# A change to a kernel

A Trainium2 kernel in Tile for eight cores. Each change is traced through the code before it is run; then its result is given, and at the end why.

## The inputs

From the reference program:

~~~python
kernel_name = 'mk_decoder_preln_d1_seqx_r8_bb8fcf'
~~~

The reference program's inputs, by name, type and shape, before any split over the cores:

~~~text
x: bfloat16 [4, 256, 256]
ctx_2048: bfloat16 [4, 256, 256]
L0_attn_Wq: bfloat16 [256, 2048]
L0_attn_Wk: bfloat16 [256, 512]
L0_attn_Wv: bfloat16 [256, 512]
L0_attn_Wo: bfloat16 [2048, 256]
L0_attn_gq: bfloat16 [128]
L0_attn_gk: bfloat16 [128]
L0_xattn_Wq: bfloat16 [256, 256]
L0_xattn_bq: bfloat16 [256]
L0_xattn_Wkv: bfloat16 [256, 512]
L0_xattn_bkv: bfloat16 [512]
L0_xattn_Wp: bfloat16 [256, 256]
L0_xattn_bp: bfloat16 [256]
L0_ffn_w1: bfloat16 [682, 256]
L0_ffn_w3: bfloat16 [682, 256]
L0_ffn_w2: bfloat16 [256, 682]
~~~

## The kernel

This version passes the check below. Lines that stand in the diff are not repeated here, as marked.

~~~python
import math
from concourse import bass, mybir
F32 = mybir.dt.float32
BF = mybir.dt.bfloat16
F16 = mybir.dt.float16
ALU = mybir.AluOpType
# ... lines 7 to 12 stand in the diff
        "ctx_2048": (("core_a", "core_b"), "hbm", None),
    }
def kernel(tc, ins, outs):
    nc = tc.nc
    V, S, G, T, SY = nc.vector, nc.scalar, nc.gpsimd, nc.tensor, nc.sync
    groups = [list(range(8))]
    pid = nc.partition_id()
    own = (pid % 2) * 128
# ... lines 21 to 214 stand in the diff
                S.activation(out=pr[:, hh, :], in_=pS[:, 256 * hh:256 * hh + 256], func=ACTF.Exp,
                             scale=qrs[:, h:h + 1], bias=nb[:, h:h + 1], accum_out=sums[:, h:h + 1])
            V.reciprocal(out=rsum[:, sl], in_=sums[:, sl])
            for hh in range(4):
# ... lines 219 to 251 stand in the diff
        V.tensor_tensor(out=osc[:], in0=hsw[:], in1=sw[:, 1:2], op=ALU.mult)
# ... lines 253 to 409 stand in the diff
        with tc.collective(replica_groups=groups, shared_outs=[every[:]], sems=1) as cc:
            (recv,) = cc.sems
            cc.remote_dma_broadcast_einops(every[:], y[:], remote_sem=recv, repeat="R p f -> S p R f")
            cc.wait_inc(recv, 16, acquire=[every[:]])
        SY.dma_start(out=outs[0][:, :, :].rearrange("b (t p) d -> p (b t) d", p=128), in_=every[:])
~~~

## The check

Each version is built for the chip and then run in the instruction-level simulator with its race detector on. The run must end, and the outputs must be finite and agree with the reference within bounds. A version can fail by a data race, a semaphore race, a deadlock, NaN or inf, wrong values, a read of memory that it has not written, or a refusal by the build. The simulator fills memory that was never written with NaN and refuses most reads of bytes that still belong to an earlier tile. Tile gives a tile its slot at its first write; tiles of one tag take their slots in the order in which the code first writes them, while other ready work may be reordered; a deadlock over slots is found when the kernel is built. The race detector takes semaphore waits and drains, with what follows from them, as order. Queue order serves between TensorE's matmuls and transposes, except in the row-tile case below; on another engine it does not order a compute instruction's write after an earlier compute instruction's read, whatever the distance. It also counts as data races, when nothing orders them, two engines on one PSUM bank and 32-partition quadrant, reads included; two matmuls from different row tiles of one tiling mode into one bank and quadrant; and two Pool instructions in which different Q7 cores both read or both write the same 16 partitions, the cores being counted from each operand's start partition. A wait on an engine's compute instruction covers its earlier compute instructions. Most reads of SBUF or PSUM bytes last written under another tensor's name are refused, padding included.

## Change 1, to the kernel above

~~~diff
--- before.py
+++ after.py
@@ -7,6 +7,7 @@
 ACTF = mybir.ActivationFunctionType
 AX = mybir.AxisListType
 MAGIC = 12582912.0
+NW = 682 * 256
 def input_shard_spec():
     return {
         "x": (("core_a", "core_b"), None, None),
@@ -21,194 +22,209 @@
     with (
         tc.sbuf_pool(name="cst", bufs=1) as cst,
         tc.sbuf_pool(name="wk", bufs=2) as wk,
-        tc.psum_pool(name="ps1", bufs=2) as ps1,
-        tc.psum_pool(name="ps2", bufs=3) as ps2,
+        tc.psum_pool(name="psa", bufs=2) as psa,
+        tc.psum_pool(name="psb", bufs=3) as psb,
+        tc.psum_pool(name="psc", bufs=1) as psc,
     ):
-        def P1(dt=F32):
-            n = 512 if dt == F32 else 1024
-            return ps1.tile([128, n], dt, name="p1", tag="p1")
-        def P2():
-            return ps2.tile([128, 1024], F32, name="p2", tag="p2")
+        def PA():
+            return psa.tile([128, 1024], F32, name="pa", tag="pa")
+        def PB(dt=F32):
+            return psb.tile([128, 512 if dt == F32 else 1024], dt, name="pb", tag="pb")
+        def PC():
+            return psc.tile([128, 512], F32, name="pc", tag="pc")
+        S.preload_act_table_set("natural_log_exp_and_others")
+        ones = cst.tile([128, 128], BF, name="ones")
+        V.memset(ones[:], 1.0)
+        ident = cst.tile([128, 128], BF, name="ident")
+        G.affine_select(out=ident[:], in_=ones[:], pattern=[[-1, 128]], compare_op=ALU.is_equal,
+                        fill=0.0, base=0, channel_multiplier=1)
         def load(eng, name, shape, src, dt=BF):
             t = cst.tile(shape, dt, name=name)
             eng.dma_start(out=t[:], in_=src)
             return t
         x_sb = load(SY, "x_sb", [128, 2, 256], ins["x"][0].rearrange("(t p) d -> p t d", p=128))
         ctx_sb = load(S, "ctx_sb", [128, 256], ins["ctx_2048"][0])
+        wk_sb = load(SY, "wk_sb", [128, 2, 512], ins["L0_attn_Wk"].rearrange("(k p) n -> p k n", p=128))
         wkv_x = load(S, "wkv_x", [128, 2, 512], ins["L0_xattn_Wkv"].rearrange("(k p) n -> p k n", p=128))
-        wk_sb = load(SY, "wk_sb", [128, 2, 512], ins["L0_attn_Wk"].rearrange("(k p) n -> p k n", p=128))
-        wv_sb = load(SY, "wv_sb", [128, 2, 512], ins["L0_attn_Wv"].rearrange("(k p) n -> p k n", p=128))
-        wq_sb = load(SY, "wq_sb", [128, 2, 2048], ins["L0_attn_Wq"].rearrange("(k p) n -> p k n", p=128))
-        brow = cst.tile([128, 1024], BF, name="brow")
-        G.memset(brow[:], 0.0)
-        G.dma_start(out=brow[0:1, 0:512], in_=ins["L0_xattn_bkv"][None, :])
-        G.dma_start(out=brow[0:1, 512:768], in_=ins["L0_xattn_bq"][None, :])
-        G.dma_start(out=brow[0:1, 768:1024], in_=ins["L0_xattn_bp"][None, :])
+        wq_d = ins["L0_attn_Wq"].rearrange("(k p) n -> p k n", p=128)
+        wq_g = []
+        for g in range(4):
+            wq_g.append(load(SY, f"wq{g}", [128, 2, 512], wq_d[:, :, 512 * g:512 * g + 512]))
+        brow = cst.tile([1, 1024], BF, name="brow")
+        S.dma_start(out=brow[0:1, 0:512], in_=ins["L0_xattn_bkv"][None, :])
         gq = load(S, "gq", [128, 1], ins["L0_attn_gq"][:, None])
         gk = load(S, "gk", [128, 1], ins["L0_attn_gk"][:, None])
+        wv_sb = load(S, "wv_sb", [128, 2, 512], ins["L0_attn_Wv"].rearrange("(k p) n -> p k n", p=128))
+        wsh = cst.tile([64, 3, 341], BF, name="wsh")
+        names = ("L0_ffn_w1", "L0_ffn_w3", "L0_ffn_w2")
+        for i, nm in enumerate(names):
+            SY.dma_start(out=wsh[:, i, :],
+                         in_=ins[nm][:, :].flatten().rearrange("(p f) -> p f", f=341)[bass.ds(pid * 64, 64), :])
         x_own = load(SY, "x_own", [128, 256], ins["x"][0, bass.ds(own, 128), :])
         wo_sb = load(SY, "wo_sb", [128, 16, 256], ins["L0_attn_Wo"].rearrange("(h p) n -> p h n", p=128))
+        SY.dma_start(out=brow[0:1, 512:768], in_=ins["L0_xattn_bq"][None, :])
+        SY.dma_start(out=brow[0:1, 768:1024], in_=ins["L0_xattn_bp"][None, :])
         xwq = load(SY, "xwq", [128, 2, 256], ins["L0_xattn_Wq"].rearrange("(k p) n -> p k n", p=128))
-        xwp = load(SY, "xwp", [128, 2, 256], ins["L0_xattn_Wp"].rearrange("(k p) n -> p k n", p=128))
         wraw = cst.tile([128, 3, 1536], BF, name="wraw")
-        G.memset(wraw[:], 0.0)
-        for i, nm in enumerate(("L0_ffn_w1", "L0_ffn_w3")):
+        w2v = wraw[:, 2, :].rearrange("p (k n) -> p k n", k=2)
+        V.memset(wraw[:, 0:2, 1280:1536], 0.0)
+        V.memset(w2v[:, :, 682:768], 0.0)
+        for i, nm in enumerate(names[:2]):
             SY.dma_start(out=wraw[:, i, 0:1280].rearrange("p (b d) -> p b d", b=5),
                          in_=ins[nm][0:640].rearrange("(b p) d -> p b d", p=128))
             SY.dma_start(out=wraw[0:42, i, 1280:1536], in_=ins[nm][640:682])
-        w2v = wraw[:, 2, :].rearrange("p (k n) -> p k n", k=2)
         SY.dma_start(out=w2v[:, :, 0:682], in_=ins["L0_ffn_w2"].rearrange("(k p) n -> p k n", p=128))
-        ones = cst.tile([128, 128], BF, name="ones")
-        V.memset(ones[:], 1.0)
-        ones_f = cst.tile([128, 128], F32, name="ones_f")
-        V.memset(ones_f[:], 1.0)
-        ones_h = cst.tile([128, 1], F16, name="ones_h")
-        V.memset(ones_h[:], 1.0)
-        neg_h = cst.tile([128, 128], F16, name="neg_h")
-        V.memset(neg_h[:], -1024.0)
-        ident = cst.tile([128, 128], BF, name="ident")
-        G.affine_select(out=ident[:], in_=ones[:], pattern=[[-1, 128]], compare_op=ALU.is_equal,
-                        fill=0.0, base=0, channel_multiplier=1)
+        xwp = load(SY, "xwp", [128, 2, 256], ins["L0_xattn_Wp"].rearrange("(k p) n -> p k n", p=128))
         maskf = cst.tile([128, 384], BF, name="maskf")
         G.memset(maskf[:], 0.0)
         G.affine_select(out=maskf[:], in_=maskf[:], pattern=[[-1, 384]], compare_op=ALU.is_ge,
                         fill=-1.0e30, base=128, channel_multiplier=1)
-        bdm = cst.tile([128, 4, 128], BF, name="bdm")
-        V.memset(bdm[:], 0.0)
-        for j in range(4):
-            V.memset(bdm[32 * j:32 * j + 32, j, :], 1.0)
-        gqk = cst.tile([128, 1], F32, name="gqk")
-        V.tensor_tensor(out=gqk[:], in0=gq[:], in1=gk[:], op=ALU.mult)
-        epss = cst.tile([128, 3], F32, name="epss")
+        kpad = cst.tile([128, 16, 32], BF, name="kpad")
+        G.memset(kpad[:].rearrange("p a b -> p (a b)").bitcast(F32), 0.0)
+        G.memset(kpad[:, :, 16:19], 1.0)
+        mine = cst.tile([128, 778], BF, name="mine")
+        mstat = mine[:, 768:778].bitcast(F32)
+        V.memset(mstat, 0.0)
+        ident_h = cst.tile([128, 128], F16, name="ident_h")
+        G.tensor_copy(out=ident_h[:], in_=ident[:])
+        qbt = cst.tile([128, 4, 640], BF, name="qbt")
+        G.memset(qbt[:].rearrange("p a b -> p (a b)").bitcast(F32), 0.0)
+        qslot = qbt[:].rearrange("p g (j c) -> p g j c", c=160)
+        quarter = cst.tile([1, 128], BF, name="quarter")
+        V.memset(quarter[:], 0.25)
+        ones_f = cst.tile([128, 128], F32, name="ones_f")
+        G.memset(ones_f[:], 1.0)
+        ones_h = cst.tile([128, 1], F16, name="ones_h")
+        V.memset(ones_h[:], 1.0)
+        neg_h = cst.tile([128, 128], F16, name="neg_h")
+        G.memset(neg_h[:], -1024.0)
+        gqks = cst.tile([128, 1], F32, name="gqks")
+        V.scalar_tensor_tensor(out=gqks[:], in0=gq[:], scalar=math.sqrt(128.0), in1=gk[:],
+                               op0=ALU.mult, op1=ALU.mult)
+        epss = cst.tile([128, 2], F32, name="epss")
         V.memset(epss[:, 0:1], 1e-5)
         V.memset(epss[:, 1:2], 128e-6)
-        V.memset(epss[:, 2:3], math.log(255.0))
-        def rsqrt(out, in_, which, scale=1.0):
-            S.activation(out=out, in_=in_, func=ACTF.Ln, bias=epss[:, which:which + 1], scale=scale)
+        def rsqrt(out, in_, which):
+            S.activation(out=out, in_=in_, func=ACTF.Ln, bias=epss[:, which:which + 1])
             S.activation(out=out, in_=out, func=ACTF.Exp, scale=-0.5)
-        def layernorm(xin, out_bf, sfx):
+        def layernorm(xin, out_bf, pool):
             st = wk.tile([128, 6], F32, name="lnst")
             mv = wk.tile([128, 2], F32, name="lnmv")
             rs = wk.tile([128, 1], F32, name="lnrs")
             V.bn_stats(out=st[:], in_=xin)
             V.bn_aggr(out=mv[:], in_=st[:])
-            rsqrt(rs[:], mv[:, 1:2], 0)
+            if pool:
+                G.tensor_scalar(out=rs[:], in0=mv[:, 1:2], scalar1=1e-5, scalar2=-0.5, op0=ALU.add, op1=ALU.pow)
+            else:
+                rsqrt(rs[:], mv[:, 1:2], 0)
             V.tensor_scalar(out=out_bf, in0=xin, scalar1=mv[:, 0:1], scalar2=rs[:],
                             op0=ALU.subtract, op1=ALU.mult)
-        pt = P1(BF)
-        for k in range(2):
-            T.transpose(pt[:, 128 * k:128 * k + 128], ctx_sb[:, 128 * k:128 * k + 128], ident[:])
-        ctxT = cst.tile([128, 2, 128], BF, name="ctxT")
-        V.tensor_copy(out=ctxT[:].rearrange("p a b -> p (a b)"), in_=pt[:, 0:256])
-        pkv = P1()
-        for k in range(2):
-            T.matmul(pkv[:], ctxT[:, k, :], wkv_x[:, k, :], start=(k == 0), stop=False)
-        T.matmul(pkv[:], ones[:], brow[:, 0:512], start=False, stop=True)
-        def quant16(src, dst, pre):
+        xnT = cst.tile([128, 2, 256], BF, name="xnT")
+        for t in range(2):
+            xn = wk.tile([128, 256], BF, name="xn")
+            layernorm(x_sb[:, t, :], xn[:], False)
+            pt = PB(BF)
+            for k in range(2):
+                T.transpose(pt[:, 128 * k:128 * k + 128], xn[:, 128 * k:128 * k + 128], ident[:])
+            V.tensor_copy(out=xnT[:, :, 128 * t:128 * t + 128],
+                          in_=pt[:, 0:256].rearrange("p (a b) -> p a b", a=2))
+        pk = PA()
+        kT = cst.tile([128, 4, 256], BF, name="kT")
+        for hf in range(2):
+            o = slice(512 * hf, 512 * hf + 512)
+            for g in (2 * hf, 2 * hf + 1):
+                for k in range(2):
+                    T.matmul(pk[:, 256 * g:256 * g + 256], wk_sb[:, k, 128 * g:128 * g + 128], xnT[:, k, :],
+                             start=(k == 0), stop=(k == 1))
+            ksq = wk.tile([128, 512], BF, name="ksq")
+            S.activation(out=ksq[:], in_=pk[:, o], func=ACTF.Square)
+            ks = PB()
+            T.matmul(ks[:], ones[:], ksq[:], start=True, stop=True)
+            krs = wk.tile([128, 512], F32, name="krs")
+            rsqrt(krs[:], ks[:], 1)
+            V.scalar_tensor_tensor(out=kT[:, 2 * hf:2 * hf + 2, :].rearrange("p a b -> p (a b)"), in0=pk[:, o],
+                                   scalar=gqks[:], in1=krs[:], op0=ALU.mult, op1=ALU.mult)
+        qT = cst.tile([128, 16, 128], BF, name="qT")
+        qsq = cst.tile([128, 16, 128], BF, name="qsq")
+        pss = PC()
+        for g in range(4):
+            pq = PB()
+            for hh in range(4):
+                for k in range(2):
+                    T.matmul(pq[:, 128 * hh:128 * hh + 128], wq_g[g][:, k, 128 * hh:128 * hh + 128],
+                             xnT[:, k, bass.ds(own, 128)], start=(k == 0), stop=(k == 1))
+            S.copy(out=qT[:, 4 * g:4 * g + 4, :].rearrange("p a b -> p (a b)"), in_=pq[:])
+            V.tensor_tensor(out=qsq[:, 4 * g:4 * g + 4, :], in0=qT[:, 4 * g:4 * g + 4, :],
+                            in1=qT[:, 4 * g:4 * g + 4, :], op=ALU.mult)
+            for h in range(4 * g, 4 * g + 4):
+                T.matmul(pss[:, h:h + 1], qsq[:, h, :], ones[:, 0:1], start=True, stop=True)
+        qrs = cst.tile([128, 16], F32, name="qrs")
+        rsqrt(qrs[:], pss[:, 0:16], 1)
+        v_sb = cst.tile([128, 2, 512], BF, name="v_sb")
+        pv = PA()
+        for t in range(2):
+            for k in range(2):
+                T.matmul(pv[:, 512 * t:512 * t + 512], xnT[:, k, 128 * t:128 * t + 128], wv_sb[:, k, :],
+                         start=(k == 0), stop=(k == 1))
+            S.copy(out=v_sb[:, t, :], in_=pv[:, 512 * t:512 * t + 512])
+        def quant16(src, dst):
             am = wk.tile([128, 16], F32, name="q_am")
             sc = wk.tile([128, 16], F32, name="q_sc")
             rc = wk.tile([128, 16], F32, name="q_rc")
             t = wk.tile([128, 16, 16], F32, name="q_t")
             V.tensor_reduce(out=am[:], in_=src, axis=AX.X, op=ALU.max, apply_absolute_value=True)
-            V.tensor_scalar(out=sc[:], in0=am[:], scalar1=pre / 127.0, scalar2=1e-8,
-                            op0=ALU.mult, op1=ALU.max)
+            V.tensor_scalar(out=sc[:], in0=am[:], scalar1=1.0 / 127.0, scalar2=1e-8, op0=ALU.mult, op1=ALU.max)
             V.reciprocal(out=rc[:], in_=sc[:])
-            if pre != 1.0:
-                V.tensor_scalar(out=rc[:], in0=rc[:], scalar1=pre, scalar2=None, op0=ALU.mult)
             V.tensor_tensor(out=t[:], in0=src, in1=rc[:].unsqueeze(2).to_broadcast([128, 16, 16]), op=ALU.mult)
             V.tensor_scalar(out=t[:], in0=t[:], scalar1=MAGIC, scalar2=-MAGIC, op0=ALU.add, op1=ALU.add)
-            V.tensor_tensor(out=dst, in0=t[:], in1=sc[:].unsqueeze(2).to_broadcast([128, 16, 16]), op=ALU.mult)
-        kpad = cst.tile([128, 16, 32], BF, name="kpad")
-        G.memset(kpad[:], 0.0)
-        G.memset(kpad[:, :, 16:19], 1.0)
-        quant16(pkv[:, 0:256].rearrange("p (h c) -> p h c", c=16), kpad[:, :, 0:16], 1.0)
+            return t, sc
+        pt = PB(BF)
+        for k in range(2):
+            T.transpose(pt[:, 128 * k:128 * k + 128], ctx_sb[:, 128 * k:128 * k + 128], ident[:])
+        ctxT = cst.tile([128, 2, 128], BF, name="ctxT")
+        V.tensor_copy(out=ctxT[:].rearrange("p a b -> p (a b)"), in_=pt[:, 0:256])
+        pkv = PB()
+        for k in range(2):
+            T.matmul(pkv[:], ctxT[:, k, :], wkv_x[:, k, :], start=(k == 0), stop=False)
+        T.matmul(pkv[:], ones[0:1, :], brow[0:1, 0:512], start=False, stop=True)
         vraw = wk.tile([128, 256], BF, name="vraw")
         S.copy(out=vraw[:], in_=pkv[:, 256:512])
-        mine = cst.tile([128, 768], BF, name="mine")
-        pt = P1(BF)
+        t16, s16 = quant16(pkv[:, 0:256].rearrange("p (h c) -> p h c", c=16), None)
+        V.tensor_tensor(out=kpad[:, :, 0:16], in0=t16[:], in1=s16[:].unsqueeze(2).to_broadcast([128, 16, 16]),
+                        op=ALU.mult)
+        pt = PB(BF)
         kflat = kpad[:].rearrange("p h c -> p (h c)")
+        for k in range(2):
+            T.transpose(pt[:, 512 + 128 * k:640 + 128 * k], vraw[:, 128 * k:128 * k + 128], ident[:])
         for g in range(4):
             T.transpose(pt[:, 128 * g:128 * g + 128], kflat[:, 128 * g:128 * g + 128], ident[:])
-        for k in range(2):
-            T.transpose(pt[:, 512 + 128 * k:640 + 128 * k], vraw[:, 128 * k:128 * k + 128], ident[:])
-        V.tensor_copy(out=mine[:], in_=pt[:, 0:768])
-        allkv = cst.tile([128, 8, 768], BF, name="allkv")
+        V.tensor_copy(out=mine[:, 0:768], in_=pt[:, 0:768])
+        V.tensor_reduce(out=mstat[:, 0:2], in_=mine[:, 512:768].rearrange("p (k t) -> p k t", k=2), axis=AX.X,
+                        op=ALU.max, apply_absolute_value=True)
+        V.tensor_reduce(out=mstat[0:64, 2:5], in_=wsh[:], axis=AX.X, op=ALU.add, apply_absolute_value=True)
+        allkv = cst.tile([128, 8, 778], BF, name="allkv")
         with tc.collective(replica_groups=groups, shared_outs=[allkv[:]], sems=1) as cc:
             (recv,) = cc.sems
             cc.remote_dma_broadcast_einops(allkv[:], mine[:], remote_sem=recv, repeat="R p f -> S p R f")
             cc.wait_inc(recv, 16, acquire=[allkv[:]])
-        xnT = cst.tile([128, 2, 256], BF, name="xnT")
-        for t in range(2):
-            xn = wk.tile([128, 256], BF, name="xn")
-            layernorm(x_sb[:, t, :], xn[:], t)
-            pt = P1(BF)
-            for k in range(2):
-                T.transpose(pt[:, 128 * k:128 * k + 128], xn[:, 128 * k:128 * k + 128], ident[:])
-            V.tensor_copy(out=xnT[:, :, 128 * t:128 * t + 128],
-                          in_=pt[:, 0:256].rearrange("p (a b) -> p a b", a=2))
-        v_sb = cst.tile([128, 2, 512], BF, name="v_sb")
-        pk = P2()
-        for t in range(2):
-            for k in range(2):
-                T.matmul(pk[:, 512 * t:512 * t + 512], xnT[:, k, 128 * t:128 * t + 128], wk_sb[:, k, :],
-                         start=(k == 0), stop=(k == 1))
-        pv = P2()
-        for t in range(2):
-            for k in range(2):
-                T.matmul(pv[:, 512 * t:512 * t + 512], xnT[:, k, 128 * t:128 * t + 128], wv_sb[:, k, :],
-                         start=(k == 0), stop=(k == 1))
-        ksq = cst.tile([128, 1024], F32, name="ksq")
-        S.activation(out=ksq[:], in_=pk[:], func=ACTF.Square)
-        kss = cst.tile([128, 8], F32, name="kss")
-        V.tensor_reduce(out=kss[:], in_=ksq[:].rearrange("p (a b) -> p a b", b=128), axis=AX.X, op=ALU.add)
-        krs = cst.tile([128, 8], F32, name="krs")
-        rsqrt(krs[:], kss[:], 1)
-        kn = cst.tile([128, 8, 128], BF, name="kn")
-        V.tensor_tensor(out=kn[:], in0=pk[:].rearrange("p (a b) -> p a b", b=128),
-                        in1=krs[:].unsqueeze(2).to_broadcast([128, 8, 128]), op=ALU.mult)
-        S.copy(out=v_sb[:].rearrange("p a b -> p (a b)"), in_=pv[:])
-        gqks = cst.tile([128, 1], F32, name="gqks")
-        V.tensor_scalar(out=gqks[:], in0=gqk[:], scalar1=math.sqrt(128.0), scalar2=None, op0=ALU.mult)
-        pt = P1(BF)
-        for t in range(2):
-            for g in range(4):
-                o = g * 256 + t * 128
-                T.transpose(pt[:, o:o + 128], kn[:, 4 * t + g, :], ident[:])
-        kT = cst.tile([128, 4, 256], BF, name="kT")
-        V.tensor_scalar(out=kT[:].rearrange("p a b -> p (a b)"), in0=pt[:], scalar1=gqks[:], scalar2=None,
-                        op0=ALU.mult)
-        qT = cst.tile([128, 16, 128], BF, name="qT")
-        qsq = cst.tile([128, 16, 128], BF, name="qsq")
-        pss = P1()
-        for g in range(4):
-            pq = P1()
-            for hh in range(4):
-                h = 4 * g + hh
-                for k in range(2):
-                    T.matmul(pq[:, 128 * hh:128 * hh + 128], wq_sb[:, k, 128 * h:128 * h + 128],
-                             xnT[:, k, bass.ds(own, 128)], start=(k == 0), stop=(k == 1))
-            S.copy(out=qT[:, 4 * g:4 * g + 4, :].rearrange("p a b -> p (a b)"), in_=pq[:])
-            V.tensor_tensor(out=qsq[:, 4 * g:4 * g + 4, :], in0=qT[:, 4 * g:4 * g + 4, :],
-                            in1=qT[:, 4 * g:4 * g + 4, :], op=ALU.mult)
-        for h in range(16):
-            T.matmul(pss[:, h:h + 1], qsq[:, h, :], ones[:, 0:1], start=True, stop=True)
-        qrs = cst.tile([128, 16], F32, name="qrs")
-        rsqrt(qrs[:], pss[:, 0:16], 1)
+        stat = allkv[:, :, 768:778].bitcast(F32)
         mx = cst.tile([128, 16], F32, name="mx")
         nb = cst.tile([128, 16], F32, name="nb")
         sums = cst.tile([128, 16], F32, name="sums")
         rsum = cst.tile([128, 16], F32, name="rsum")
         aoT = cst.tile([128, 16, 128], BF, name="aoT")
+        pw = PC()
+        T.matmul(pw[:, 0:256], ident[:], x_own[:], start=True, stop=False, skip_group_check=True)
         for g in range(4):
             sl = slice(4 * g, 4 * g + 4)
-            pS = P2()
+            pS = PA()
             for hh in range(4):
                 o = pS[:, 256 * hh:256 * hh + 256]
                 T.matmul(o, qT[:, 4 * g + hh, :], kT[:, g, :], start=True, stop=False)
                 T.matmul(o, ident[:], maskf[:, bass.ds(128 - own, 256)], start=False, stop=True)
-            V.tensor_reduce(out=mx[:, sl], in_=pS[:].rearrange("p (a b) -> p a b", b=256), axis=AX.X, op=ALU.max)
+            V.tensor_reduce(out=mx[:, sl], in_=pS[:].rearrange("p (a b) -> p a b", b=256), axis=AX.X, op=ALU.max,
+                            negate=True)
             V.tensor_tensor(out=nb[:, sl], in0=mx[:, sl], in1=qrs[:, sl], op=ALU.mult)
-            V.tensor_scalar(out=nb[:, sl], in0=nb[:, sl], scalar1=-1.0, scalar2=None, op0=ALU.mult)
             pr = wk.tile([128, 4, 256], BF, name="pr")
             for hh in range(4):
                 h = 4 * g + hh
@@ -219,33 +235,142 @@
                 h = 4 * g + hh
                 V.tensor_scalar(out=pr[:, hh, :], in0=pr[:, hh, :], scalar1=rsum[:, h:h + 1], scalar2=None,
                                 op0=ALU.mult)
-            ptr = P1(BF)
+            ptr = PB(BF)
             for t in range(2):
                 for hh in range(4):
                     o = t * 512 + hh * 128
                     T.transpose(ptr[:, o:o + 128], pr[:, hh, 128 * t:128 * t + 128], ident[:])
             prT = wk.tile([128, 2, 512], BF, name="prT")
             V.tensor_copy(out=prT[:].rearrange("p a b -> p (a b)"), in_=ptr[:])
-            po = P1()
+            po = PB()
             for t in range(2):
                 T.matmul(po[:], v_sb[:, t, 128 * g:128 * g + 128], prT[:, t, :], start=(t == 0), stop=(t == 1))
             S.copy(out=aoT[:, sl, :].rearrange("p a b -> p (a b)"), in_=po[:])
-        pw = P1()
-        for h in range(16):
-            T.matmul(pw[:, 0:256], aoT[:, h, :], wo_sb[:, h, :], start=(h == 0), stop=(h == 15))
+            for h in range(4 * g, 4 * g + 4):
+                T.matmul(pw[:, 0:256], aoT[:, h, :], wo_sb[:, h, :], start=False, stop=(h == 15),
+                         skip_group_check=True)
         x1 = cst.tile([128, 256], F32, name="x1")
-        V.tensor_tensor(out=x1[:], in0=pw[:, 0:256], in1=x_own[:], op=ALU.add)
-        asum = cst.tile([128, 3], F32, name="asum")
-        for i in range(3):
-            junk = wk.tile([128, 1536], BF, name="junk")
-            S.activation(out=junk[:], in_=wraw[:, i, :], func=ACTF.Abs, accum_out=asum[:, i:i + 1])
-        pa = P1()
-        T.matmul(pa[:, 0:3], ones_f[:], asum[:], start=True, stop=True)
+        S.copy(out=x1[:], in_=pw[:, 0:256])
+        def norm_T(xin, sfx, pre):
+            xn = wk.tile([128, 256], BF, name="xn")
+            layernorm(xin, xn[:], True)
+            pt = PB(BF)
+            for k in range(2):
+                T.transpose(pt[:, 128 * k:128 * k + 128], xn[:, 128 * k:128 * k + 128], ident[:])
+            o = cst.tile([128, 2, 128], BF, name="nT" + sfx)
+            V.tensor_scalar(out=o[:].rearrange("p a b -> p (a b)"), in0=pt[:, 0:256], scalar1=pre, scalar2=None,
+                            op0=ALU.mult)
+            return o
+        x1T = norm_T(pw[:, 0:256], "c", 0.25)
+        pq = PB()
+        for k in range(2):
+            T.matmul(pq[:, 0:256], x1T[:, k, :], xwq[:, k, :], start=(k == 0), stop=False)
+        T.matmul(pq[:, 0:256], quarter[0:1, :], brow[0:1, 512:768], start=False, stop=True)
+        t16, s16 = quant16(pq[:, 0:256].rearrange("p (h c) -> p h c", c=16), None)
+        V.tensor_tensor(out=qslot[:, :, :, 0:16], in0=t16[:].rearrange("p (g j) c -> p g j c", j=4),
+                        in1=s16[:].rearrange("p (g j) -> p g j", j=4).unsqueeze(3).to_broadcast([128, 4, 4, 16]),
+                        op=ALU.mult)
+        q1 = []
+        for hf in range(2):
+            pt = PB(BF)
+            for b in range(8):
+                g, j = 2 * hf + b // 4, b % 4
+                T.transpose(pt[:, 128 * b:128 * b + 128], qbt[:, g, 128 * j:128 * j + 128], ident[:])
+            t = cst.tile([128, 2, 4, 128], BF, name=f"q1{hf}")
+            tf = t[:].rearrange("p a b c -> p (a b c)")
+            if hf == 0:
+                V.tensor_copy(out=tf, in_=pt[:])
+            else:
+                S.copy(out=tf, in_=pt[:])
+            q1.append(t)
+        kx = allkv[:, :, 0:512].rearrange("p r (g t) -> p g r t", g=4)
+        vmx = cst.tile([128, 2], F32, name="vmx")
+        V.tensor_reduce(out=vmx[:], in_=stat[:, :, 0:2].rearrange("p r k -> p k r"), axis=AX.X, op=ALU.max)
+        vs = cst.tile([128, 2], F32, name="vs")
+        V.tensor_scalar(out=vs[:], in0=vmx[:], scalar1=1.0 / 127.0, scalar2=1e-8, op0=ALU.mult, op1=ALU.max)
+        vr = cst.tile([128, 2], F32, name="vr")
+        V.reciprocal(out=vr[:], in_=vs[:])
+        vT = allkv[:, :, 512:768].rearrange("p r (k t) -> p k r t", k=2)
+        vq = cst.tile([128, 2, 8, 128], F16, name="vq")
+        for k in range(2):
+            G.tensor_scalar(out=vq[:, k], in0=vT[:, k], scalar1=vr[:, k:k + 1], scalar2=1536.0,
+                            op0=ALU.mult, op1=ALU.add)
+        vi = cst.tile([128, 8, 256], F16, name="vi")
+        for hb in range(2):
+            pt = PB(F16)
+            for b in range(4):
+                for k in range(2):
+                    T.transpose(pt[:, 256 * b + 128 * k:256 * b + 128 * k + 128], vq[:, k, 4 * hb + b, :],
+                                ident_h[:])
+            V.tensor_scalar(out=vi[:, 4 * hb:4 * hb + 4, :].rearrange("p a b -> p (a b)"), in0=pt[:],
+                            scalar1=-1536.0, scalar2=None, op0=ALU.add)
+        cm = cst.tile([128, 16], F32, name="cm")
+        co = cst.tile([128, 16, 16], BF, name="co")
+        acc = PC()
+        LN255 = math.log(255.0)
+        for g in range(4):
+            sl = slice(4 * g, 4 * g + 4)
+            for j in range(4):
+                pS = PA()
+                for nb_ in range(2):
+                    T.matmul(pS[:, 512 * nb_:512 * nb_ + 512], q1[g // 2][:, g % 2, j, :],
+                             kx[:, g, 4 * nb_:4 * nb_ + 4, :], start=True, stop=True)
+                V.tensor_reduce(out=cm[:, 4 * g + j:4 * g + j + 1], in_=pS[:], axis=AX.X, op=ALU.max, negate=True)
+            r1 = wk.tile([128, 4], F32, name="r1")
+            V.tensor_scalar(out=qslot[:, g, :, 16], in0=cm[:, sl], scalar1=LN255, scalar2=None, op0=ALU.add)
+            V.scalar_tensor_tensor(out=r1[:], in0=cm[:, sl], scalar=LN255, in1=qslot[:, g, :, 16],
+                                   op0=ALU.add, op1=ALU.subtract)
+            V.tensor_copy(out=qslot[:, g, :, 17], in_=r1[:])
+            V.tensor_tensor(out=qslot[:, g, :, 18], in0=r1[:], in1=qslot[:, g, :, 17], op=ALU.subtract)
+            pt = PB(BF)
+            for j in range(4):
+                T.transpose(pt[:, 128 * j:128 * j + 128], qbt[:, g, 128 * j:128 * j + 128], ident[:])
+            qbd = wk.tile([128, 512], BF, name="qbd")
+            V.tensor_copy(out=qbd[:], in_=pt[:, 0:512])
+            a0 = 128 * g
+            for kb in range(8):
+                pE = PB()
+                T.matmul(pE[:], kx[:, g, kb, :], qbd[:], start=True, stop=True)
+                u = wk.tile([128, 4, 128], F16, name="u", bufs=4)
+                S.activation(out=u[:].rearrange("p b c -> p (b c)"), in_=pE[:], func=ACTF.Exp)
+                n = wk.tile([128, 4, 128], F16, name="n", bufs=4)
+                G.tensor_scalar(out=n[:].rearrange("p b c -> p (b c)"), in0=u[:].rearrange("p b c -> p (b c)"),
+                                scalar1=1.0, scalar2=1024.0, op0=ALU.mult, op1=ALU.add)
+                first, last = kb == 0, kb == 7
+                T.matmul(acc[:, a0:a0 + 64], neg_h[:], vi[:, kb, 64 * g:64 * g + 64], start=first, stop=False,
+                         skip_group_check=True)
+                for j in range(4):
+                    T.matmul(acc[:, a0 + 64 + j:a0 + 65 + j], u[:, j, :], ones_h[:], start=False, stop=last,
+                             skip_group_check=True)
+                for j in range(4):
+                    T.matmul(acc[:, a0 + 16 * j:a0 + 16 * j + 16], n[:, j, :],
+                             vi[:, kb, 64 * g + 16 * j:64 * g + 16 * j + 16], start=False, stop=last,
+                             skip_group_check=True)
+            rs = wk.tile([128, 4], F32, name="crs")
+            V.reciprocal(out=rs[:], in_=acc[:, a0 + 64:a0 + 68])
+            V.tensor_tensor(out=co[:, sl, :], in0=acc[:, a0:a0 + 64].rearrange("p (a b) -> p a b", b=16),
+                            in1=rs[:].unsqueeze(2).to_broadcast([128, 4, 16]), op=ALU.mult)
+        pt = PB(BF)
+        coflat = co[:].rearrange("p a b -> p (a b)")
+        for k in range(2):
+            T.transpose(pt[:, 128 * k:128 * k + 128], coflat[:, 128 * k:128 * k + 128], ident[:])
+        coT = cst.tile([128, 2, 128], BF, name="coT")
+        for k in range(2):
+            V.tensor_scalar(out=coT[:, k, :], in0=pt[:, 128 * k:128 * k + 128], scalar1=vs[:, k:k + 1],
+                            scalar2=None, op0=ALU.mult)
+        pp = PB()
+        for k in range(2):
+            T.matmul(pp[:, 0:256], coT[:, k, :], xwp[:, k, :], start=(k == 0), stop=False)
+        T.matmul(pp[:, 0:256], ones[0:1, :], brow[0:1, 768:1024], start=False, stop=True)
+        x2 = cst.tile([128, 256], F32, name="x2")
+        V.tensor_tensor(out=x2[:], in0=pp[:, 0:256], in1=x1[:], op=ALU.add)
+        pa = PB()
+        T.matmul(pa[:, 0:24], ones_f[:], stat[:, :, 2:5], start=True, stop=True)
         sw = cst.tile([128, 3], F32, name="sw")
-        thr = cst.tile([128, 6], F32, name="thr")
-        V.tensor_scalar(out=sw[:], in0=pa[:, 0:3], scalar1=1.0 / (682 * 256), scalar2=None, op0=ALU.mult)
-        V.tensor_scalar(out=thr[:, 0:3], in0=sw[:], scalar1=0.5, scalar2=None, op0=ALU.mult)
-        V.tensor_scalar(out=thr[:, 3:6], in0=sw[:], scalar1=-0.5, scalar2=None, op0=ALU.mult)
+        V.tensor_reduce(out=sw[:], in_=pa[:, 0:24].rearrange("p (r i) -> p i r", i=3), axis=AX.X, op=ALU.add)
+        V.tensor_scalar(out=sw[:], in0=sw[:], scalar1=1.0 / NW, scalar2=None, op0=ALU.mult)
+        rw = cst.tile([128, 3], F32, name="rw")
+        V.reciprocal(out=rw[:], in_=sw[:])
         hsw = cst.tile([128, 1], F32, name="hsw")
         V.tensor_scalar(out=hsw[:], in0=sw[:, 0:1], scalar1=0.5, scalar2=None, op0=ALU.mult)
         osc = cst.tile([128, 1], F32, name="osc")
@@ -253,157 +378,52 @@
         V.tensor_tensor(out=osc[:], in0=osc[:], in1=sw[:, 2:3], op=ALU.mult)
         wqt = cst.tile([128, 3, 1536], BF, name="wqt")
         for i in range(3):
-            ta = wk.tile([128, 1536], BF, name="ta")
-            tb = wk.tile([128, 1536], BF, name="tb")
-            V.tensor_scalar(out=ta[:], in0=wraw[:, i, :], scalar1=thr[:, i:i + 1], scalar2=None, op0=ALU.is_gt)
-            V.tensor_scalar(out=tb[:], in0=wraw[:, i, :], scalar1=thr[:, 3 + i:4 + i], scalar2=None, op0=ALU.is_lt)
-            V.tensor_tensor(out=wqt[:, i, :], in0=ta[:], in1=tb[:], op=ALU.subtract)
+            for c in range(2):
+                cs = slice(768 * c, 768 * c + 768)
+                G.tensor_scalar(out=wqt[:, i, cs], in0=wraw[:, i, cs], scalar1=rw[:, i:i + 1], scalar2=192.0,
+                                op0=ALU.mult, op1=ALU.add)
+                G.tensor_scalar(out=wqt[:, i, cs], in0=wqt[:, i, cs], scalar1=193.0, scalar2=191.0,
+                                op0=ALU.min, op1=ALU.max)
         w13T = cst.tile([128, 2, 2, 768], BF, name="w13T")
         for i in range(2):
             for k in range(2):
-                pt = P1(BF)
+                pt = PB(BF)
                 for b in range(6):
                     T.transpose(pt[:, 128 * b:128 * b + 128],
                                 wqt[:, i, 256 * b + 128 * k:256 * b + 128 * k + 128], ident[:])
-                S.copy(out=w13T[:, i, k, :], in_=pt[:, 0:768])
+                S.activation(out=w13T[:, i, k, :], in_=pt[:, 0:768], func=ACTF.Copy, bias=-192.0)
         w2T = cst.tile([128, 6, 256], BF, name="w2T")
         w2q = wqt[:, 2, :].rearrange("p (k n) -> p k n", k=2)
         for hb in range(2):
-            pt = P1(BF)
+            pt = PB(BF)
             for b in range(3):
                 for k in range(2):
                     T.transpose(pt[:, 256 * b + 128 * k:256 * b + 128 * k + 128],
                                 w2q[:, k, 128 * (3 * hb + b):128 * (3 * hb + b) + 128], ident[:])
-            S.copy(out=w2T[:, 3 * hb:3 * hb + 3, :].rearrange("p a b -> p (a b)"), in_=pt[:, 0:768])
-        vT = allkv[:, :, 512:768].rearrange("p r (k t) -> p k r t", k=2)
-        vmx = cst.tile([128, 2], F32, name="vmx")
-        for k in range(2):
-            V.tensor_reduce(out=vmx[:, k:k + 1], in_=vT[:, k], axis=AX.XY, op=ALU.max, apply_absolute_value=True)
-        vs = cst.tile([128, 2], F32, name="vs")
-        V.tensor_scalar(out=vs[:], in0=vmx[:], scalar1=1.0 / 127.0, scalar2=1e-8, op0=ALU.mult, op1=ALU.max)
-        vr = cst.tile([128, 2], F32, name="vr")
-        V.reciprocal(out=vr[:], in_=vs[:])
-        vq = cst.tile([128, 2, 1024], BF, name="vq")
-        for k in range(2):
-            vt1 = wk.tile([128, 8, 128], F32, name="vt1")
-            V.tensor_scalar(out=vt1[:], in0=vT[:, k], scalar1=vr[:, k:k + 1], scalar2=MAGIC,
-                            op0=ALU.mult, op1=ALU.add)
-            V.tensor_scalar(out=vq[:, k, :].rearrange("p (a b) -> p a b", b=128), in0=vt1[:], scalar1=-MAGIC,
-                            scalar2=None, op0=ALU.add)
-        vi = cst.tile([128, 8, 256], BF, name="vi")
-        for hb in range(2):
-            pt = P1(BF)
-            for b in range(4):
-                for k in range(2):
-                    kb = 4 * hb + b
-                    T.transpose(pt[:, 256 * b + 128 * k:256 * b + 128 * k + 128],
-                                vq[:, k, 128 * kb:128 * kb + 128], ident[:])
-            V.tensor_copy(out=vi[:, 4 * hb:4 * hb + 4, :].rearrange("p a b -> p (a b)"), in_=pt[:])
-        def norm_T(xin, sfx):
-            xn = wk.tile([128, 256], BF, name="xn")
-            layernorm(xin, xn[:], sfx)
-            pt = P1(BF)
-            for k in range(2):
-                T.transpose(pt[:, 128 * k:128 * k + 128], xn[:, 128 * k:128 * k + 128], ident[:])
-            o = cst.tile([128, 2, 128], BF, name="nT" + sfx)
-            V.tensor_copy(out=o[:].rearrange("p a b -> p (a b)"), in_=pt[:, 0:256])
-            return o
-        x1T = norm_T(x1[:], "c")
-        pq = P1()
-        for k in range(2):
-            T.matmul(pq[:, 0:256], x1T[:, k, :], xwq[:, k, :], start=(k == 0), stop=False)
-        T.matmul(pq[:, 0:256], ones[:], brow[:, 512:768], start=False, stop=True)
-        qpad = cst.tile([128, 16, 32], BF, name="qpad")
-        G.memset(qpad[:], 0.0)
-        quant16(pq[:, 0:256].rearrange("p (h c) -> p h c", c=16), qpad[:, :, 0:16], 0.25)
-        qflat = qpad[:].rearrange("p h c -> p (h c)")
-        cqT = cst.tile([128, 4, 128], BF, name="cqT")
-        pt = P1(BF)
-        for g in range(4):
-            T.transpose(pt[:, 128 * g:128 * g + 128], qflat[:, 128 * g:128 * g + 128], ident[:])
-        V.tensor_copy(out=cqT[:].rearrange("p a b -> p (a b)"), in_=pt[:, 0:512])
-        kx = allkv[:, :, 0:512].rearrange("p r (g t) -> p g r t", g=4)
-        cm = cst.tile([128, 16], F32, name="cm")
-        co = cst.tile([128, 16, 16], BF, name="co")
-        qm = cst.tile([128, 16, 32], BF, name="qm")
-        G.tensor_copy(out=qm[:], in_=qpad[:])
-        qmflat = qm[:].rearrange("p h c -> p (h c)")
-        for g in range(4):
-            sl = slice(4 * g, 4 * g + 4)
-            for j in range(4):
-                pS = P2()
-                for nb_ in range(2):
-                    T.matmul(pS[:, 512 * nb_:512 * nb_ + 512], cqT[32 * j:32 * j + 32, g, :],
-                             kx[32 * j:32 * j + 32, g, 4 * nb_:4 * nb_ + 4, :], start=True, stop=True)
-                V.tensor_reduce(out=cm[:, 4 * g + j:4 * g + j + 1], in_=pS[:], axis=AX.X, op=ALU.max, negate=True)
-            r1 = wk.tile([128, 4], F32, name="r1")
-            V.tensor_copy(out=qm[:, sl, 16], in_=cm[:, sl])
-            V.tensor_tensor(out=r1[:], in0=cm[:, sl], in1=qm[:, sl, 16], op=ALU.subtract)
-            V.tensor_copy(out=qm[:, sl, 17], in_=r1[:])
-            V.tensor_tensor(out=qm[:, sl, 18], in0=r1[:], in1=qm[:, sl, 17], op=ALU.subtract)
-            pt = P1(BF)
-            T.transpose(pt[:, 0:128], qmflat[:, 128 * g:128 * g + 128], ident[:])
-            qbd = wk.tile([128, 4, 128], BF, name="qbd")
-            V.tensor_tensor(out=qbd[:], in0=bdm[:], in1=pt[:, 0:128].unsqueeze(1).to_broadcast([128, 4, 128]),
-                            op=ALU.mult)
-            acc = P1()
-            for b2 in range(4):
-                pE = P2()
-                for b in range(2):
-                    T.matmul(pE[:, 512 * b:512 * b + 512], kx[:, g, 2 * b2 + b, :],
-                             qbd[:].rearrange("p a b -> p (a b)"), start=True, stop=True)
-                u = wk.tile([128, 2, 4, 128], F16, name="u", bufs=3)
-                S.activation(out=u[:].rearrange("p a b c -> p (a b c)"), in_=pE[:], func=ACTF.Exp,
-                             bias=epss[:, 2:3])
-                n = wk.tile([128, 2, 4, 128], F16, name="n", bufs=3)
-                G.tensor_scalar(out=n[:].rearrange("p a b c -> p (a b c)"),
-                                in0=u[:].rearrange("p a b c -> p (a b c)"), scalar1=1.0, scalar2=1024.0,
-                                op0=ALU.mult, op1=ALU.add)
-                for b in range(2):
-                    kb = 2 * b2 + b
-                    first, last = kb == 0, kb == 7
-                    T.matmul(acc[:, 0:64], neg_h[:], vi[:, kb, 64 * g:64 * g + 64], start=first, stop=False,
-                             skip_group_check=True)
-                    for j in range(4):
-                        T.matmul(acc[:, 16 * j:16 * j + 16], n[:, b, j, :],
-                                 vi[:, kb, 64 * g + 16 * j:64 * g + 16 * j + 16], start=False, stop=last,
-                                 skip_group_check=True)
-                        T.matmul(acc[:, 64 + j:65 + j], u[:, b, j, :], ones_h[:], start=False, stop=last,
-                                 skip_group_check=True)
-            rs = wk.tile([128, 4], F32, name="crs")
-            V.reciprocal(out=rs[:], in_=acc[:, 64:68])
-            V.tensor_tensor(out=co[:, sl, :], in0=acc[:, 0:64].rearrange("p (a b) -> p a b", b=16),
-                            in1=rs[:].unsqueeze(2).to_broadcast([128, 4, 16]), op=ALU.mult)
-        pt = P1(BF)
-        coflat = co[:].rearrange("p a b -> p (a b)")
-        for k in range(2):
-            T.transpose(pt[:, 128 * k:128 * k + 128], coflat[:, 128 * k:128 * k + 128], ident[:])
-        coT = cst.tile([128, 2, 128], BF, name="coT")
-        for k in range(2):
-            V.tensor_scalar(out=coT[:, k, :], in0=pt[:, 128 * k:128 * k + 128], scalar1=vs[:, k:k + 1],
-                            scalar2=None, op0=ALU.mult)
-        pp = P1()
-        for k in range(2):
-            T.matmul(pp[:, 0:256], coT[:, k, :], xwp[:, k, :], start=(k == 0), stop=False)
-        T.matmul(pp[:, 0:256], ones[:], brow[:, 768:1024], start=False, stop=True)
-        x2 = cst.tile([128, 256], F32, name="x2")
-        V.tensor_tensor(out=x2[:], in0=pp[:, 0:256], in1=x1[:], op=ALU.add)
-        x2T = norm_T(x2[:], "f")
-        ph1, ph3 = P2(), P2()
-        for i, ph in enumerate((ph1, ph3)):
-            for b in range(6):
-                for k in range(2):
-                    T.matmul(ph[:, 128 * b:128 * b + 128], w13T[:, i, k, 128 * b:128 * b + 128], x2T[:, k, :],
-                             start=(k == 0), stop=(k == 1))
+            S.activation(out=w2T[:, 3 * hb:3 * hb + 3, :].rearrange("p a b -> p (a b)"), in_=pt[:, 0:768],
+                         func=ACTF.Copy, bias=-192.0)
+        x2T = norm_T(x2[:], "f", 1.0)
+        ph1, ph3 = PA(), PA()
         th = cst.tile([128, 768], BF, name="th")
-        uu = cst.tile([128, 768], F32, name="uu")
+        uu = cst.tile([128, 768], BF, name="uu")
+        h3 = cst.tile([128, 768], BF, name="h3")
         gT = cst.tile([128, 6, 128], BF, name="gT")
-        S.activation(out=th[:], in_=ph1[:, 0:768], func=ACTF.Tanh, scale=hsw[:])
-        V.scalar_tensor_tensor(out=uu[:], in0=th[:], scalar=1.0, in1=ph1[:, 0:768], op0=ALU.add, op1=ALU.mult)
-        V.tensor_tensor(out=gT[:].rearrange("p a b -> p (a b)"), in0=uu[:], in1=ph3[:, 0:768], op=ALU.mult)
-        py = P1()
-        for b in range(6):
-            T.matmul(py[:, 0:256], gT[:, b, :], w2T[:, b, :], start=(b == 0), stop=(b == 5))
+        py = PB()
+        for c in range(3):
+            cs = slice(256 * c, 256 * c + 256)
+            for i, ph in enumerate((ph1, ph3)):
+                for b in (2 * c, 2 * c + 1):
+                    for k in range(2):
+                        T.matmul(ph[:, 128 * b:128 * b + 128], w13T[:, i, k, 128 * b:128 * b + 128], x2T[:, k, :],
+                                 start=(k == 0), stop=(k == 1))
+            S.activation(out=th[:, cs], in_=ph1[:, cs], func=ACTF.Tanh, scale=hsw[:])
+            S.copy(out=h3[:, cs], in_=ph3[:, cs])
+            V.scalar_tensor_tensor(out=uu[:, cs], in0=th[:, cs], scalar=1.0, in1=ph1[:, cs],
+                                   op0=ALU.add, op1=ALU.mult)
+            V.tensor_tensor(out=gT[:, 2 * c:2 * c + 2, :].rearrange("p a b -> p (a b)"), in0=uu[:, cs],
+                            in1=h3[:, cs], op=ALU.mult)
+            for b in (2 * c, 2 * c + 1):
+                T.matmul(py[:, 0:256], gT[:, b, :], w2T[:, b, :], start=(b == 0), stop=(b == 5))
         y = cst.tile([128, 256], BF, name="y")
         V.scalar_tensor_tensor(out=y[:], in0=py[:, 0:256], scalar=osc[:], in1=x2[:], op0=ALU.mult, op1=ALU.add)
         every = cst.tile([128, 8, 256], BF, name="every")
~~~

### Trace

1. Hunks in order.
 - Constant `NW = 682 * 256` is added.
 - PSUM pools become `psa` (2 x 2 banks), `psb` (3 x 1) and `psc` (1 x 1).
 - Loads: Wq is split in four, `brow` shrinks to one partition, and `wsh` holds a per-core weight slice.
 - Constants: `mine` grows to 778 columns with an F32 tail, and `qbt`, `ident_h` and `quarter` are new.
 - Self-attention builds `kT` directly, `quant16` returns its pieces, and `pw` accumulates inside the head loop.
 - Cross-attention uses zero-padded `q1` and one `acc` for all groups.
 - Weight ternarisation uses rounding around 192, and the FFN runs in three column chunks.

2. PSUM space and slots. 2·2 + 3 + 1 = 8 banks, exactly the eight of 2 KiB. Tag `pc` has one slot: `pss`, `pw`, `acc`. `pss` ends with `rsqrt(qrs[:], pss[:, 0:16], 1)`, which precedes the first `pw` write and needs nothing from `pw`. `pw` ends with `S.copy(out=x1[:]...)` and the layernorm reads; neither needs `acc`. Tag `pa`: `pk`, `pv`, `pS`..., then `ph1, ph3`, which fill both slots together with nothing later. Tag `pb`: `py` is first written after c=0's gate, and no `pb` tile follows it. No slot cycle appears.

3. Early constants. Does every byte of `wraw` get a writer? Planes 0 and 1: DMA fills 0:1280, V memsets 1280:1536 on all partitions, then DMA overwrites partitions 0:42. Plane 2: 0:682 by DMA and 682:768 by memset in each half. It is complete. `qbt` and `kpad` are zeroed through an F32 view with even lengths (2560 and 512 BF elements), so all is covered.

4. `wsh`. 682·256 = 174592 = 512·341; core pid takes rows 64·pid to 64·pid+63, the last core 448..511. In bounds. `mstat` starts at byte 1536, ten BF = five F32. V zeroes all 128 partitions, then columns 2:5 are written only on 0:64, so the upper half sends zeros. Columns 0:768 are written by `V.tensor_copy(out=mine[:, 0:768]...`. The broadcast therefore reads only written data. At the receiver the row stride of 778 BF is 389 F32, so the `stat` view stays aligned.

5. K=1 bias matmuls. `T.matmul(pkv[:], ones[0:1, :], brow[0:1, 0:512], start=False, stop=True)` follows two K=128 matmuls into the same bank. Is this a cross-row-tile conflict? The check counts different row tiles of one tiling mode; here one is the full array and the other starts at row 0, so they are not two row tiles of one mode. Operands both start at partition 0. Each slice of `brow` is loaded before its use. The Trainium skill does not say more about a mode switch, which leaves a little doubt.

6. `kT`. Loop hf=0 writes groups 0 and 1 into bank 0 of `pk`; hf=1 writes groups 2 and 3 into bank 1. Group 1's start clears the bits after group 0 is complete, so no sum is lost. `ones` against `ksq` sums the 128 features and puts the sum on every partition; `krs` has 512 columns like `pk[:, o]`. V takes one PSUM input (`pk`) and one SBUF input (`krs`). The factor is gq·gk·sqrt(128), as before. S and V on one bank are tied by Tile's bank dependencies.

7. Self-attention. `negate=True` gives -max, so dropping the -1 multiply matches. `pw` begins with `ident` times `x_own` with start, then sixteen heads with start=False. Could another start clear its bits? Its bank is the whole `psc` slot, and nothing else writes there until it is freed. The residual therefore comes in once, and `x1` copies without adding.

8. norm and q. `G.tensor_scalar(out=rs[:], in0=mv[:, 1:2], scalar1=1e-5, scalar2=-0.5, op0=ALU.add, op1=ALU.pow)` reads SBUF only, so Pool touches no PSUM. Whether Pool has `pow` is not stated by the Trainium skill; it is the least supported operand. The 0.25 goes on `x1T` and, through `quarter`, on the bias; that equals the earlier `pre` scaling, power-of-two exact.

9. `qslot`. Slot j starts at 160j = 128j + 32j, so the block `128*j:128*j+128` holds it at 32j..32j+18: j=0 → 0, j=1 → 32, j=3 → 96. The transpose then has only that head's 32 rows non-zero, matching `kx`. Columns 16:19 are still zero for the first pass. The index `q1[g // 2][:, g % 2, j, :]` matches b = 4·(g%2)+j. Writes to columns 16..18 come after the `q1` transposes in the code, and Tile orders that write after the read.

10. Exponent. Three BF pieces carry -max + ln 255 against the ones rows, so u peaks near 255 and the old bias goes. `qbd` is the four blocks side by side, equal to the old masked form.

11. `acc` shared by four groups. Group g uses columns 128g to 128g+67, up to 451 in one 512-column bank. At g=1, kb=0, start=True clears the whole bank's bits. Are group 0's sums still open? Its matmuls with kb=7 come earlier; data remain, and only bits clear. Could that first matmul, which needs only `vi`, be hoisted over group 0's accumulations, as its columns are disjoint? Tile's dependencies work by bank: TensorE pairs keep queue order, and V's reads of `rs` and `co` for group 0 are serialised against PE's next write. So the start stays after them. Columns a0+64.. find clear bits at kb=0 and overwrite; n's matmuls add onto the neg_h result.

12. `vq`: v/scale + 1536 lies in 1409..1663, where fp16 steps by 1, so the write rounds to an integer; -1536 restores it. The transpose has F16 for input, `ident_h` and output; 1024 F16 is one bank.

13. Weights. `pa` is 24 columns, reduced over r for each i, divided by NW. w/sw + 192 in BF16 steps by 1 in 128..256; ties 191.5 and 192.5 both go to 192, agreeing with strict comparisons. Clamping to 191..193 and Copy with -192 gives -1, 0, 1; padding gives 0. An immediate bias is a listed form of ACTIVATE.

14. FFN. c=0 and c=1 share bank 0 of `ph1`; c=1's matmuls wait for c=0's readers. Each 128-column group is complete before the next start. `py` accumulates b=0..5 in its own bank, start only at b=0. V's product reads two SBUF tensors.

15. Weighing. No certain fault was found. The riskiest new access is the shared `acc` bank with repeated starts; the serial group loop together with `V.reciprocal(out=rs[:], in_=acc[:, a0 + 64:a0 + 68])`, ordered by bank, closes it. Remaining doubt lies in builder acceptance (`pow` on Pool, `preload_act_table_set`) and the K=1 matmuls. The forecast is a pass.

Verdict before the run: it passes the check (chance of passing: 73 in 100).

### Result

The version was refused by the build.

~~~text
AssertionError: tensor_scalar on nc.gpsimd: op0=add and op1=pow must each be one of bypass, add, subtract, mult, max, min, is_equal, is_gt, is_ge, is_le, is_lt, the Pool engine's TENSOR_SCALAR op set (neuron-cc: NCC_IXCG966 "Instruction engine check failed (Pool)"; a bit-vector op pair is a Vector-engine-only form there, NCC_IBIR766). not_equal and the bit-vector ops run on nc.vector.tensor_scalar; divide, pow, mod and abs_max on neither engine's tensor_scalar
~~~

## Trying a fix

The build refuses the instruction that steps 8 and 15 only doubted. The message names a `tensor_scalar` on `nc.gpsimd` with op0=add and op1=pow. Only one printed line has that pair: `G.tensor_scalar(out=rs[:], in0=mv[:, 1:2], scalar1=1e-5, scalar2=-0.5, op0=ALU.add, op1=ALU.pow)`, which the change added to `layernorm`. The first two calls pass `False` and skip it; `norm_T` passes `True`, so its first call, for `x1T`, traces it. The message lists no `pow` for Pool and denies it to `nc.vector.tensor_scalar` too, so swapping `G` for `V` would not help. The other printed Pool `tensor_scalar` calls use mult, add, min and max, all listed. A repair must supply (variance + 1e-5) to the power -0.5 by other means. `rsqrt` with column 0 of `epss` does so through Ln and Exp.

~~~diff
--- before.py
+++ after.py
@@ -114,8 +114,5 @@
             V.bn_stats(out=st[:], in_=xin)
             V.bn_aggr(out=mv[:], in_=st[:])
-            if pool:
-                G.tensor_scalar(out=rs[:], in0=mv[:, 1:2], scalar1=1e-5, scalar2=-0.5, op0=ALU.add, op1=ALU.pow)
-            else:
-                rsqrt(rs[:], mv[:, 1:2], 0)
+            rsqrt(rs[:], mv[:, 1:2], 0)
             V.tensor_scalar(out=out_bf, in0=xin, scalar1=mv[:, 0:1], scalar2=rs[:],
                             op0=ALU.subtract, op1=ALU.mult)
~~~

Every layernorm now takes the path that its first two calls already took through the build, with the same epsilon and exponent, and it adds no tile or PSUM slot. The refusal came while `x1T` was being traced, so the lines before it were accepted as they were traced. The later ones, with the F16 transposes, the shared `acc` bank, the strided F32 `stat` view and the rounding around 192, are still unproven in the build and the run. A pass is likelier than not. Chance of passing: 75 in 100.

The patched version produced NaN or inf.

~~~text
concourse.bass_interp.WorkerFailure: Worker process crashed during simulation: 4 (exit code 1), 5 (exit code 1)
Worker 4 raised bass_rust.NonfiniteError: mine_175 has 3 nan elements, 0.0030125321336760924%
(The other workers' errors are in this exception's `raised`, and on stderr.)
~~~

### A second try, on top of the first

The first fault is gone: the build no longer refuses, and another fault that it hid now shows. Worker 4 reports 3 NaN elements in `mine_175`; 3 of 128 · 778 = 99584 is the printed 0.0030125%, so the tile is counted in BF elements. Columns 768:778 hold five F32 values through `mstat`. Read as BF, the low half of a finite F32 sum is an arbitrary 16-bit pattern, and eight ones in its exponent field make it NaN. The two maxima have zero low halves, since they come from BF data; 64 · 3 = 192 sums do not. The broadcast of `mine[:]`, whose tail the change added, reads them as BF. A repair needs a dtype in which every element is finite. F32 does: a pair of BF values has a finite BF as its high half. So both tiles become F32, with BF views.

~~~diff
--- before.py
+++ after.py
@@ -83,6 +83,7 @@
         G.memset(kpad[:].rearrange("p a b -> p (a b)").bitcast(F32), 0.0)
         G.memset(kpad[:, :, 16:19], 1.0)
-        mine = cst.tile([128, 778], BF, name="mine")
-        mstat = mine[:, 768:778].bitcast(F32)
+        mine_f = cst.tile([128, 389], F32, name="mine")
+        mine = mine_f[:].bitcast(BF)
+        mstat = mine_f[:, 384:389]
         V.memset(mstat, 0.0)
         ident_h = cst.tile([128, 128], F16, name="ident_h")
@@ -200,10 +201,11 @@
                         op=ALU.max, apply_absolute_value=True)
         V.tensor_reduce(out=mstat[0:64, 2:5], in_=wsh[:], axis=AX.X, op=ALU.add, apply_absolute_value=True)
-        allkv = cst.tile([128, 8, 778], BF, name="allkv")
-        with tc.collective(replica_groups=groups, shared_outs=[allkv[:]], sems=1) as cc:
+        allkv_f = cst.tile([128, 8, 389], F32, name="allkv")
+        allkv = allkv_f[:].bitcast(BF)
+        with tc.collective(replica_groups=groups, shared_outs=[allkv_f[:]], sems=1) as cc:
             (recv,) = cc.sems
-            cc.remote_dma_broadcast_einops(allkv[:], mine[:], remote_sem=recv, repeat="R p f -> S p R f")
-            cc.wait_inc(recv, 16, acquire=[allkv[:]])
-        stat = allkv[:, :, 768:778].bitcast(F32)
+            cc.remote_dma_broadcast_einops(allkv_f[:], mine_f[:], remote_sem=recv, repeat="R p f -> S p R f")
+            cc.wait_inc(recv, 16, acquire=[allkv_f[:]])
+        stat = allkv_f[:, :, 384:389]
         mx = cst.tile([128, 16], F32, name="mx")
         nb = cst.tile([128, 16], F32, name="nb")
~~~

The push now moves 389 F32 elements per partition, the same 1556 bytes, and each is finite, whether it is a packed BF pair or a statistic. The `kx` matmuls and Pool's `vT` reads take BF views of columns 0:768 only. The new risk is the F32 to BF `bitcast`, since the printed code only casts the other way. Beyond it lie the cross-attention, the rounding around 192 and the FFN, whose results the simulator may not yet have judged. Chance of passing: 77 in 100.

The patched version passed the check.

The run confirms that both patches together pass the check; neither was shown to pass alone, and the patched version was not run on a chip. The first patch cures the refusal and gives up the Pool form of the layernorm's inverse root. The second only quiets the check: the same bytes are pushed. In its cause, "eight ones in its exponent field make it NaN" needs a non-zero fraction as well; with a zero fraction the pattern is inf.

## Why change 1 failed

The message supplies the deciding rule: both ops of a Pool `tensor_scalar` must be in its list. Before the change every layernorm formed its inverse root through `rsqrt`, which ScalarE evaluates, so no `pow` was needed.

The run showed a second rule. The simulator judged the broadcast's source for finite values in the dtype of its elements. F32 statistics packed into a BF tile can fail that test although each statistic is finite, because their low halves are fractions of a number and not numbers. Before the change `mine` held 768 BF values and nothing else. With an F32 tile the push names F32 elements, and the BF keys and values remain readable through a view. The push has equal dtypes on both sides and casts nothing, so by the code it moves the same bits in either form; the statistics were not wrong values.

On a chip. The build refuses this version, so no program exists and nothing reaches a chip.

The trace in hindsight. Step 8 met the line and quoted it, then tested the operand's memory, finding no PSUM access, but left the operation itself open. Step 15 carried that as remaining doubt and still forecast a pass. The warning in the code was that the kernel before the change formed this value with `rsqrt(rs[:], mv[:, 1:2], 0)`, and that `pow` appears nowhere else in the printed code. The message gives the exact list of permitted operations.

Step 15 also named the shared `acc` bank as the riskiest access. Neither message concerns those lines, and the patched version passed with them unchanged.

Step 4 accepted the F32 `stat` view after checking that its bytes are written and aligned. Both hold, but it did not ask what those bytes look like as BF elements, which is how `mine[:]` hands them to the broadcast. The `bitcast(F32)` on the tail of a BF tile was the sign.

To carry over. When a change moves a computation to Pool's `tensor_scalar`, check each of `op0` and `op1` against that engine's permitted set: add, subtract, mult, max, min, the comparisons the message lists, and bypass. A `pow` there is refused on Pool and on the Vector engine alike, so an inverse square root needs another form. When F32 values travel in the same tile as BF data, also check that every element is finite in the dtype in which the transfer names it.
